# A change to a kernel

A Trainium2 kernel in raw Bass. Each change is traced through the code before it is run; then its result is given, and at the end why.

## The kernel

This version passes the check below. Parts that the changes do not touch are left out, as marked.

~~~python
import math
from contextlib import ExitStack
from dataclasses import dataclass, replace
import concourse.bass as bass
from concourse import mybir
F32 = mybir.dt.float32
F16 = mybir.dt.float16
BF16 = mybir.dt.bfloat16
U8 = mybir.dt.uint8
U16 = mybir.dt.uint16
I32 = mybir.dt.int32
ACT = mybir.ActivationFunctionType
ALU = mybir.AluOpType
AX = mybir.AxisListType
P = 128
BANK = 512
EPS = 1e-5
@dataclass
class Step:
    kind: str
    u: int = 0
    m: int = 0
# ... lines 23 to 37 left out
    def last(self):
        return self.hi == self.n
FILLS = {
# ... lines 41 to 52 left out
    def __init__(self):
        self.mm = self.act = self.dve = self.turn = 0
        self.held = [(0, 0)] * 8
    def lay(self, s, ring):
        n, helped, alone = FILLS[s.kind]
        s.lo, s.hi, s.n = 0, n, n
        s.bank = ring[self.turn % len(ring)]
        self.turn += 1
        s.free_act, s.free_dve = self.held[s.bank]
        add_act, add_dve = helped if s.on_act else alone
        self.mm, self.act, self.dve = self.mm + 1, self.act + add_act, self.dve + add_dve
        s.mm, s.act, s.dve, s.hi_dve = self.mm, self.act, self.dve, self.dve - 1
        self.held[s.bank] = (self.act if add_act else 0, self.dve if add_dve else 0)
def build(nc, x, wq, bq, wk, bk, wv, bv, wo_t, bo, k0, k1, k2, s0, s1, s2, out):
    batches, seq, dim = x.shape
# ... lines 68 to 73 left out
    kd = dim // P
# ... lines 75 to 79 left out
    per_bank = BANK // dim
# ... lines 81 to 83 left out
    SAFE_SCORE = 60.0
    score_scale = float(hd) ** -0.5
    SAFE_NORMS = 0.98 * SAFE_SCORE * 2.0 / score_scale
    QK_SCALE = 1024.0
    RING = 4
    PROBS = 16
    GROUP = 4
    STEP_BANKS = 2 * GROUP
    groups = batches * qblocks * heads // GROUP
    group_steps = key_tiles // 2
    att_steps = groups * group_steps
    block_groups = heads // GROUP
    O_ZEROED = 1
    SCORES = [0, 1, 2, 3]
    O_BANKS = [4, 5]
    SHARED = [6, 7]
    def projections(u):
        return [Step("qk", u, n) for n in range(2 * kd)] + [Step("v", u, m) for m in range(2)]
    def norm_turn(kind, u):
        steps = [Step("norm", u, kind), Step("xn", u, kind)]
        if kind == 1 or u:
            steps += [Step("split", u, kind), Step("flip", u, kind)]
        return steps
    def turns(kind, u):
        return [Step(kind, u, k) for k in range(kd)]
    def from_attention(u):
        return ([Step("fetch", u, half) for half in range(kd)],
                [Step("heads", u, c) for c in range(kd * tpb)], [Step("out", u, m) for m in range(2)])
    def layers(u, ahead, behind):
        steps, divide, project = [], [], []
        after = behind is not None and behind < blocks
# ... lines 115 to 123 left out
        first = 4 if u < blocks else 2
# ... lines 125 to 154 left out
        if ahead is not None:
            steps += [Step("l1", ahead, m) for m in range(2)]
            steps += [Step("l1", ahead, m) for m in range(2, kh)]
        return steps + [Step("load", u + RING - 1)]
    side = norm_turn(0, 0) + [Step("w0", 0, 0)] + turns("turn_x", 0) + [Step("w0", 0, 1), Step("w0", 0, 2), Step("w1")]
    side += [Step("l1", 0, m) for m in range(kh)]
    for u in range(2 * blocks):
        side += layers(u, u + 1 if u + 1 < 2 * blocks else None, u - 1 if 0 < u <= blocks + 1 else None)
    side = [s for s in side if s.kind != "load" or s.u < 2 * blocks]
    ahead_of_attention = [s.kind in FILLS for s in side[:[(s.kind, s.u) for s in side].index(("l2", qblocks + 1))]]
    in_turn = SCORES + SHARED + O_BANKS[1:]
    WHOLE = [in_turn[(i - sum(ahead_of_attention)) % len(in_turn)] for i in range(len(in_turn))]
# ... lines 167 to 169 left out
    def lay(s, ring, on_act):
        s.on_act = on_act
        if s.kind in FILLS:
            numbers.lay(s, ring)
        find[s.kind, s.u, s.m] = s
        work.append(s)
    while not (side[0].kind == "l2" and side[0].u == qblocks + 1):
        lay(side.pop(0), WHOLE, True)
    GAP = {"l1": 4, "l2": 4, "l3": 8, "qk": 1, "v": 2, "out": 2}
    o_left = numbers.held[O_BANKS[1]]
    LONG = {"norm": 1.0, "xn": 0.3, "split": 0.4, "flip": 1.0, "merge": 0.4, "heads": 0.26, "peak": 0.3}
    waiting, held, moves, loaded_in_parts = [], [], [], []
    def lay_idle(n):
        while side and side[0].kind not in GAP:
            s = side.pop(0)
            if s.kind == "fetch":
                held.append(s)
            elif s.kind == "load":
                loaded_in_parts.append(s.u)
                moves.extend(Step("load", s.u, part) for part in range(tpb))
            elif s.kind in LONG:
                waiting.append(s)
# ... lines 192 to 195 left out
    def lay_fetch():
        s = held.pop(0)
        lay(s, SHARED, False)
        before = sum(f.kind == "part" for f in moves)
        moves[before:before] = [Step("part", s.u, s.m, lo=part) for part in range(2 * FETCH_PARTS)]
    def lay_move(after):
        s = moves.pop(0)
        s.after = after
        work.append(s)
    def lay_long(most):
        def unfetched(s):
            return s.kind == "heads" and any(
                f.kind != "load" and (f.u, f.m) <= (s.u, s.m // tpb) for f in held + moves)
        while waiting and LONG[waiting[0].kind] <= most and not unfetched(waiting[0]):
            most -= LONG[waiting[0].kind]
            lay(waiting.pop(0), SHARED, False)
    def lay_pair(slots, narrow=False):
        s, t = side[0], side[1]
        if not s.n:
            for bank in (s, t):
                bank.on_act = bank is t and t.kind in ("l1", "l2", "qk")
                numbers.lay(bank, SHARED)
                find[bank.kind, bank.u, bank.m] = bank
            s.hi = 0
        lo, s.hi = s.hi, s.hi + slots
        work.append(replace(s, lo=lo, hi=s.hi, n=2 * s.n, mate=t, narrow=narrow))
        if s.hi == 2 * s.n:
            s.lo, s.hi = 0, s.n
            work.append(replace(t, lo=t.n, hi=t.n))
            del side[0:2]
    KEY_PARTS = 4
    GROUP_SCORES = group_steps * STEP_BANKS // 2
    KEY_TURNS = [5 * k // 2 for k in range(2 * (KEY_PARTS + 1))]
    MOVE_TURNS = [turn + 1 for turn in KEY_TURNS] + [25, 27, 29, 31]
    FETCH_PARTS = 2
    scores_left = [numbers.held[bank] for bank in SCORES]
    def lay_score(no, narrow=False):
        n, pair = divmod(no, STEP_BANKS // 2)
        if pair == 0:
            work.append(Step("att", n))
        if no % GROUP_SCORES in KEY_TURNS and no // GROUP_SCORES + 1 < groups:
            work.append(Step("keys", no // GROUP_SCORES + 1, KEY_TURNS.index(no % GROUP_SCORES)))
        elif no % GROUP_SCORES in MOVE_TURNS and moves:
            lay_move(no)
        work.append(Step("score", n, pair, narrow=narrow))
    def lay_values(tile):
        work.append(Step("values", tile // 2, tile % 2))
    def lay_turn(n):
        lay_idle(n)
        if side[0].kind != "l2":
            lay_long(math.inf)
        else:
            lay_long(1.0)
    def lay_column():
        if side[0].kind in ("sq", "range"):
            lay(side.pop(0), SHARED, False)
    lay_score(0)
    lay_score(1)
    lay_turn(0)
    lay_pair(5)
    lay_score(2)
    lay_pair(5)
    lay_score(3)
    lay_pair(6)
    def lay_one_step(n):
        lay_turn(n)
        gap = GAP[side[0].kind]
        for pair in range(2):
            lay_pair(gap, True)
            lay_score(4 * n + pair, True)
        for tile in range(2):
            lay_values(2 * (n - 1) + tile)
            lay_score(4 * n + 2 + tile, True)
    def lay_two_steps(n):
        lay_turn(n)
        gap, narrow = GAP[side[0].kind], side[0].kind != "l3"
        for pair in range(4):
            lay_pair(gap, narrow)
            lay_score(4 * n + pair, narrow)
        if side[0].kind == "l2" and side[0].n:
            lay_long(1.0)
        for tile in range(4):
            lay_values(2 * (n - 1) + tile)
            if tile == 2:
                lay_column()
            if n + 1 < att_steps:
                lay_score(4 * n + 4 + tile, True)
    for n in range(1, att_steps, 2):
        if side[0].kind == "l1" and n + 1 < att_steps:
            lay_one_step(n)
            lay_one_step(n + 1)
        else:
            lay_two_steps(n)
        if (n + 1) % group_steps == 0 and n + 1 < att_steps:
            work.append(Step("o", n // group_steps))
        if n == group_steps * (groups // 2) - 7:
            assert ("v", blocks - 1, 1) in find
    work.append(Step("o", groups - 1))
    while held:
        lay_fetch()
    while moves:
        lay_move(0)
    lay_long(math.inf)
    if side[0].n:
        lay_pair(2 * side[0].n - side[0].hi)
    work.append(Step("att_end"))
    tail_at = len(work)
    TAIL = SCORES + SHARED + O_BANKS[1:]
    numbers.turn = 0
    numbers.held[O_BANKS[1]] = (0, 0)
    while side:
        s = side.pop(0)
        lay(s, TAIL, True)
        if s.kind in FILLS and s.bank == O_BANKS[1] and s.free_act == s.free_dve == 0:
            s.free_o = O_ZEROED + groups
    done_fast = (numbers.mm, numbers.act, numbers.dve)
    again_a, again_b = len(work), 0
    redo = 2 * blocks
    for i in range(blocks):
        if i + 1 < RING:
            lay(Step("load", redo + i), WHOLE, True)
    for i in range(blocks):
        u = redo + i
        for s in norm_turn(1, u) + [Step("merge", u)] + [Step("gqk", u, n) for n in range(2 * kd)] + [
                Step("v", u, 0), Step("v", u, 1)]:
            lay(s, WHOLE, True)
        lay(Step("load", u + RING - 1), WHOLE, True)
    again_b = len(work)
    done_inputs = (numbers.mm, numbers.act, numbers.dve)
    redo_out = redo + blocks
    for i in range(blocks):
        u = redo_out + i
        fetch, divide, project = from_attention(u)
        for s in fetch + divide + project + norm_turn(2, u) + [Step("l1", u, m) for m in range(kh)] + [
                Step("l2", u, m) for m in range(kh)] + [Step("l3", u, t) for t in range(tpb // per_bank)]:
            lay(s, WHOLE, True)
        if u + RING - 1 < redo_out + blocks:
            lay(Step("load", u + RING - 1), WHOLE, True)
    def block_of(u):
        return u % blocks
    changes_before, changes = {}, 0
    for s in work:
        if s.mate and s.last():
            changes_before[s.mm] = changes
            changes += 4 if s.kind == "l3" else 2
    norm_no, place, read_before, last_read = {}, {}, {}, find["l1", 0, kh - 1].mm
    for s in work:
        if s.kind == "norm":
            norm_no[s.u, s.m] = len(norm_no)
            place[s.u, s.m] = 0 if s.m == 1 or s.u == 0 else 1
            if place[s.u, s.m]:
                read_before[s.u], last_read = last_read, find["l1", s.u, kh - 1].mm
    flip_no = {(s.u, s.m): no for no, s in enumerate(s for s in work if s.kind == "flip")}
    merge_no = {u: no for no, u in enumerate(s.u for s in work if s.kind == "merge")}
    splits_before, squares_read, splits, last_qk = {}, {}, 0, None
    for s in work:
        if s.kind == "split":
            squares_read[s.u, s.m] = find["sq", last_qk, 0].mm if last_qk is not None else 0
            splits += 1
        elif s.kind == "qk" and s.last() and s.m >= 2:
            splits_before[s.u, s.m], last_qk = splits, s.u
    stores, last_norm = {}, {}
    for s in work:
        if s.kind == "l3":
            stores[s.u] = 1
        if s.kind == "norm":
            last_norm[s.u] = norm_no[s.u, s.m]
    def stores_until(u):
        return 32 * sum(stores.get(v, 0) for v in range(u % RING, u + 1, RING))
    with ExitStack() as ctx:
        def sb(name, shape, dt):
            return ctx.enter_context(nc.sbuf_tensor(name, shape, dt))
        def sem(name):
            return ctx.enter_context(nc.semaphore(name))
        pe, dve, act, pool, sp = nc.tensor, nc.vector, nc.scalar, nc.gpsimd, nc.sync
        psum = ctx.enter_context(nc.psum_tensor("psum", [P, 8, BANK], F32))
        x_sb = sb("x_sb", [P, RING, tpb, dim], F32)
        v_sb = sb("v_sb", [P, tokens // P, heads, va], F32)
        w0 = sb("w0", [P, kd, hidden], F16)
        w1 = sb("w1", [P, kh, hidden], F16)
        w2 = sb("w2", [P, kh, dim], F16)
        wq_sb = sb("wq_sb", [P, kd, dim], F32)
        wk_sb = sb("wk_sb", [P, kd, dim], F32)
        wv_sb = sb("wv_sb", [P, kd, dim], F32)
        wo_sb = sb("wo_sb", [P, kd, dim], F32)
        bq_sb = sb("bq_sb", [P, kd], F32)
        bk_sb = sb("bk_sb", [P, kd], F32)
        bv_sb = sb("bv_sb", [P, dim], F32)
        bo_sb = sb("bo_sb", [P, dim], F32)
        h0_hi = sb("h0_hi", [P, kh, BANK], F16)
        h0_lo = sb("h0_lo", [P, kh, BANK], F16)
        h1_hi = sb("h1_hi", [P, kh, BANK], F16)
        h1_lo = sb("h1_lo", [P, kh, BANK], F16)
        prob = sb("prob", [P, PROBS, BANK], F32)
        q_st = sb("q_st", [P, 4, BANK], F16)
        k_st = sb("k_st", [P, 4, seq], F16)
        xn = sb("xn", [P, 2, tpb, dim], F32)
        xs = sb("xs", [P, 2, kd, tpb, P], F16)
        at = sb("at", [P, kd, BANK], F32)
        piece = sb("piece", [P, 2 * kd, 2, BANK], F16)
        square = sb("square", [P, 2, BANK], BF16)
        att_t = sb("att_t", [P, kd, BANK], F32)
        den_t = sb("den_t", [P, kd, BANK], F32)
        o_sb = sb("o_sb", [P, 2, BANK], F32)
# ... lines 400 to 411 left out
        table = sb("table", [1, 2], F32)
        xt = xn[:, 1].rearrange("p t d -> p (t d)").bitcast(F16).rearrange("p (h k t) -> p h k t", h=2, k=kd)
        row_words = xn[:, 0].rearrange("p t d -> p (t d)").bitcast(U16).rearrange("p (t k d w) -> p w k t d", k=kd, d=P, w=2)
        turned = xn[:, 0].rearrange("p t d -> p (t d)").bitcast(U16).rearrange("p (w k t) -> p w k t", w=2, k=kd)
        at_words = at[:].rearrange("p k t -> p (k t)").bitcast(U16).rearrange("p (k t w) -> p w k t", k=kd, w=2)
        raw_words = prob[:].rearrange("p s c -> p (s c)")
        n0, n1, n2 = 2 * kd * hidden // 4, kh * hidden // 4, kh * dim // 4
        assert n0 + n1 + n2 <= PROBS * BANK
        k0_raw = raw_words[:, 0:n0].bitcast(U8).rearrange("p (k n) -> p k n", k=2 * kd)
        k1_raw = raw_words[:, n0:n0 + n1].bitcast(U8).rearrange("p (k n) -> p k n", k=kh)
        k2_raw = raw_words[:, n0 + n1:n0 + n1 + n2].bitcast(U8).rearrange("p (k n) -> p k n", k=kh)
        def internal(name, shape, dt):
            return nc.dram_tensor(name, shape, dt, kind="Internal").ap()
        x1_dram = internal("x1_rows", (tokens, dim), F32)
        q_dram = internal("q_halves", (dim, 2, 2, tokens), F16)
        k_dram = internal("k_halves", (dim, 2, tokens), F16)
        att_dram = internal("att_rows", (dim, tokens), F32)
        den_dram = internal("den_rows", (heads, tokens), F32)
        max_dram = internal("max_rows", (batches * heads, seq), F32)
        gqk_dram = internal("qk_rows", (2, dim, tokens), F32)
        x_in = [sem(f"x_in{i}") for i in range(RING)]
        x_out = [sem(f"x_out{i}") for i in range(RING)]
# ... lines 434 to 443 left out
        w0_done, w1_act, w1_dve, w2_done, qk_scaled = (
            sem(n) for n in ("w0_done", "w1_act", "w1_dve", "w2_done", "qk_scaled"))
        mm_done, act_done, dve_done = sem("mm_done"), sem("act_done"), sem("dve_done")
        ln, ln_x, split, flipped, merged, squared, peaked, bo_added, halves = (
            sem(n) for n in ("ln", "ln_x", "split", "flipped", "merged", "squared", "peaked", "bo_added", "halves"))
        qk_sem, exp_sem, pv_sem = sem("qk"), sem("exp"), sem("pv")
        o_half, o_copied, den_inv, att_ready = sem("o_half"), sem("o_copied"), sem("den_inv"), sem("att_ready")
        g_zero, g_in, g_pe, g_max, g_mout, g_mrow, g_exp, g_pv, g_o = (
            sem(n) for n in ("g_zero", "g_in", "g_pe", "g_max", "g_mout", "g_mrow", "g_exp", "g_pv", "g_o"))
        g_out = [sem(f"g_out{n}") for n in range(2)]
        CONSTS = 6
        IDENT = 3
        FACTOR0, SCALARS = 4, 10
        WEIGHTS_IN = 16 * 10
        LN_STEPS = 2 * tpb + 13
        STAGE = 16 * 2 * (KEY_PARTS + 1)
        O_MOVE = 16 * 2 * GROUP
# ... lines 461 to 464 left out
        def pieces_out(m, n):
            return 16 * n * (2 - m % 2)
        def wait_hi(engine, s):
            if s.on_act:
                engine.wait_ge(act_done, s.act)
            else:
                engine.wait_ge(dve_done, s.hi_dve)
        def x_loads(u):
            return sum(tpb if v in loaded_in_parts else 1 for v in range(u % RING, u + 1, RING) if v)
        def load_x(u):
            i = block_of(u)
            ts = slice(i * tpb, (i + 1) * tpb)
            sp.dma_start(x_sb[:, u % RING], (x_tiles if u < blocks else x1_tiles)[:, ts, :]).then_inc(x_in[u % RING], 16)
        def load_x_part(u, t):
            i = block_of(u)
            sp.dma_start(x_sb[:, u % RING, t, :], (x_tiles if u < blocks else x1_tiles)[:, i * tpb + t, :]
                         ).then_inc(x_in[u % RING], 16)
        def load_x0(queue, t):
            queue.dma_start(x_sb[:, 0, t, :], x_tiles[:, t, :]).then_inc(x0_in[t], 16)
        def act_loads():
            for t in range(1, tpb, 2):
                load_x0(act, t)
            for k in range(kd):
                act.dma_start(k0_raw[:, k::kd, :], k0.rearrange("(h k p) n -> p k h n", p=P, k=kd)[:, k]
                              ).then_inc(k0_in[k], 16)
        def sp_loads():
# ... lines 491 to 499 left out
            for dst, src in ((wq_sb, wq), (wk_sb, wk), (wv_sb, wv), (wo_sb, wo_t)):
                sp.dma_start(dst[:], src.rearrange("(k p) n -> p k n", p=P)).then_inc(weights_in, 16)
            for dst, src in ((bq_sb, bq), (bk_sb, bk)):
                for k in range(kd):
                    sp.dma_start(dst[:, k:k + 1], src[k * hpt:(k + 1) * hpt].rearrange("h a e -> (h e) a")
                                 ).then_inc(weights_in, 16)
            sp.dma_start(bv_sb[:], bv.rearrange("h a e -> a (h e)").broadcast_to((P, dim))).then_inc(weights_in, 16)
            sp.dma_start(bo_sb[:], bo.rearrange("(a n) -> a n", a=1).broadcast_to((P, dim))).then_inc(weights_in, 16)
            for u in range(1, RING - 1):
                load_x(u)
        def pool_constants():
# ... lines 511 to 524 left out
            pool.wait_ge(w1_dve, kh // 2)
            pool.tensor_scalar(w2[:], k2_raw, 2.0, -1.0, ALU.mult, ALU.add).then_inc(w2_done, 1)
            pool.wait_ge(weights_in, WEIGHTS_IN)
            for w in (wq_sb, wk_sb, bq_sb, bk_sb):
# ... lines 529 to 548 left out
        def dve_w0(m):
            cols = slice(*((0, hidden // 4), (hidden // 4, hidden // 2), (hidden // 2, hidden))[m])
            for k in range(kd):
                dve.wait_ge(k0_in[k], 16)
                dve.tensor_tensor(w0[:, k, cols], k0_raw[:, k, cols], k0_raw[:, kd + k, cols], ALU.subtract
                                  ).then_inc(w0_done, 1)
        def dve_w1():
            dve.wait_ge(scal_done, SCALARS)
            for k in range(1, kh, 2):
                dve.wait_ge(k1_in[k // 2], 16)
                dve.tensor_scalar(w1[:, k, :], k1_raw[:, k, :], scal[:, 13:14], scal[:, 14:15], ALU.mult, ALU.add
                                  ).then_inc(w1_dve, 1)
        def act_w1():
            act.wait_ge(scal_done, SCALARS)
            for k in range(0, kh, 2):
                act.wait_ge(k1_in[k // 2], 16)
                act.activation(w1[:, k, :], k1_raw[:, k, :], ACT.Identity, scale=scal[:, 13:14], bias=scal[:, 14:15]
                               ).then_inc(w1_act, 1)
        def pe_steps(steps):
            for s in steps:
# ... lines 569 to 574 left out
                elif s.kind == "att_end":
                    pe.wait_ge(exp_sem, exp_no(STEP_BANKS * att_steps - 1))
                elif s.mate:
                    pe_pair(s)
# ... lines 579 to 584 left out
        def pe_warm_up(n):
            for _ in range(n):
                pe.matmul(psum[:, find["turn_x", 0, 0].bank, 0:P], ident[:], ident[:], start=True, stop=True)
        def pe_factors():
            pe.wait_ge(consts, IDENT)
            pe_warm_up(8)
            pe.wait_ge(scal_in, 16 * 3)
            pe.matmul(psum[:, find["turn_x", 0, 1].bank, 0:3], ident[0:1, 0:1].broadcast_to((1, P)), scal[0:1, 0:3], start=True, stop=True
                      ).then_inc(factors, 1)
        def act_factors():
            act.wait_ge(factors, 1)
            act.activation(scal[:, 0:3], psum[:, find["turn_x", 0, 1].bank, 0:3], ACT.Copy).then_inc(factors, 1)
        def pe_turn_first():
            pe_warm_up(6)
            pe.wait_ge(factors, 2)
            for t in range(tpb):
                pe.wait_ge(ln_x, t + 1)
                for k in range(kd):
                    mm = pe.transpose(psum[:, find["turn_x", 0, k].bank, t * P:(t + 1) * P], xn[:, 0, t, k * P:(k + 1) * P],
                                      ident[:])
                    if t == tpb - 1:
                        mm.then_inc(mm_done, 1)
        def pe_fill(s):
            u, m, bank = s.u, s.m, s.bank
# ... lines 609 to 615 left out
            for j in range(s.lo, s.hi):
                if s.kind == "l1":
                    half, k = divmod(j, kd)
                    if u and m == 0 and j == 0:
# ... lines 620 to 627 left out
                    if u == 0 and m == 0 and half == 1:
                        pe.wait_ge(dve_done, find["turn_x", u, k].dve)
                    mm = pe.matmul(psum[:, bank, :], w0[:, k, m * P:(m + 1) * P], xt[:, half, k, :],
                                   start=(j == 0), stop=(j == s.n - 1))
                elif s.kind == "l2":
                    half, k = divmod(j, kh)
                    if m == 0 and half == 0:
                        wait_hi(pe, find["l1", u, k])
                        if u == 0 and k % 2 == 0:
                            pe.wait_ge(w1_act, k // 2 + 1)
                        if u == 0 and k % 2 == 1:
                            pe.wait_ge(w1_dve, k // 2 + 1)
                    if m == 0 and half == 1:
                        pe.wait_ge(dve_done, find["l1", u, k].dve)
                    mm = pe.matmul(psum[:, bank, :], w1[:, k, m * P:(m + 1) * P], (h0_hi, h0_lo)[half][:, k, :],
                                   start=(j == 0), stop=(j == s.n - 1))
                elif s.kind == "l3":
                    t, jj = divmod(j, 2 * kh)
                    half, k = divmod(jj, kh)
                    if m == 0 and t == 0 and half == 0:
                        wait_hi(pe, find["l2", u, k])
                        if u == 0:
                            pe.wait_ge(w2_done, 1)
                    if m == 0 and t == 0 and half == 1:
                        pe.wait_ge(dve_done, find["l2", u, k].dve)
                    tile = m * per_bank + t
                    mm = pe.matmul(psum[:, bank, t * dim:(t + 1) * dim], (h1_hi, h1_lo)[half][:, k, tile * P:(tile + 1) * P],
                                   w2[:, k, :], start=(jj == 0), stop=(jj == 2 * kh - 1))
                elif s.kind in ("qk", "gqk"):
                    if m == 0 and j == 0:
                        pe.wait_ge(merged, 2 * (merge_no[u] + 1))
                        pe.wait_ge(qk_scaled, 4)
                    w, half = (wq_sb, wk_sb)[m % 2], m // 2
                    mm = pe.matmul(psum[:, bank, :], w[:, j, half * P:(half + 1) * P], at[:, j, :],
                                   start=(j == 0), stop=(j == kd - 1))
                elif s.kind == "sq":
                    pe.wait_ge(squared, 2 * kd * u + j + 1)
                    pe.wait_ge(consts, CONSTS)
                    mm = pe.matmul(psum[32 * j:32 * j + 32, bank, :], head_ones[:], squares(j), start=True, stop=True)
                elif s.kind in ("v", "out"):
                    t, k = divmod(j, kd)
                    tile = m * per_bank + t
                    if s.kind == "out" and j == 0:
                        pe.wait_ge(att_ready, ready_after(u, m))
                    src, w = (at, wv_sb) if s.kind == "v" else (att_t, wo_sb)
                    mm = pe.matmul(psum[:, bank, t * dim:(t + 1) * dim], src[:, k, tile * P:(tile + 1) * P],
                                   w[:, k, :], start=(k == 0), stop=(k == kd - 1))
                elif s.kind == "range":
                    pe.wait_ge(peaked, 1)
                    mm = pe.transpose(psum[0:1, bank, 0:P], peak[:], ident[:])
            if s.last():
                mm.then_inc(mm_done, 1)
        def out_no(u):
            return u - blocks if u < redo else u - redo_out + blocks
        def ready_after(u, m):
            return 2 * tpb * out_no(u) + tpb + per_bank * (m + 1)
        def columns_of(narrow):
            width = P // 4 if narrow else P
            return [slice(c, c + width) for c in range(0, P, width)]
        def pe_pair(s):
            u, n = s.u, s.mate.n
            if s.lo == 0:
                for bank in (s, s.mate):
                    if bank.free_act:
                        pe.wait_ge(act_done, bank.free_act)
                    if bank.free_dve:
                        pe.wait_ge(dve_done, bank.free_dve)
            length = n // 2 if s.kind == "l3" else n
            for i in range(s.lo, s.hi):
                part, turned = (i // (2 * length), i // length % 2) if s.kind == "l3" else (0, i // length)
                j = i % length
                if turned and j == 0:
                    pe.wait_ge(halves, changes_before[s.mm] + 2 * (part + 1))
                term, k = divmod(j, length // 2) if s.kind in ("l1", "l2", "l3") else (0, j)
                column = part
                if s.kind in ("v", "out"):
                    column, k = divmod(j, kd)
                if not turned:
                    if s.kind == "l1" and s.m == 0 and i == 0:
                        pe.wait_ge(flipped, 16 * (flip_no[u, 0 if u < blocks else 2] + 1))
                    elif s.kind == "l2" and s.m == 0 or s.kind == "l3" and part == 0:
                        before = find["l1" if s.kind == "l2" else "l2", u, k]
                        if term == 0:
                            wait_hi(pe, before)
                        else:
                            pe.wait_ge(dve_done, before.dve)
                    elif s.kind == "qk" and s.m == 0 and i == 0:
                        pe.wait_ge(merged, 2 * (merge_no[u] + 1))
                        pe.wait_ge(qk_scaled, 4)
                    elif s.kind == "out" and i == 0:
                        pe.wait_ge(att_ready, ready_after(u, 1))
                for bank, first in ((s, 0), (s.mate, 1)):
                    r, m = (first + turned + part) % 2, bank.m
                    rows, cols = slice(64 * r, 64 * r + 64), slice(m * P, (m + 1) * P)
                    wide = slice(0, BANK)
                    if s.kind == "l1":
                        w, a = w0[rows, k, cols], xt[rows, term, k, :]
                    elif s.kind == "l2":
                        w, a = w1[rows, k, cols], (h0_hi, h0_lo)[term][rows, k, :]
                    elif s.kind == "qk":
                        w, a = (wq_sb, wk_sb)[m % 2][rows, k, m // 2 * P:(m // 2 + 1) * P], at[rows, k, :]
                    else:
                        tile = m * per_bank + column
                        src, wide_w = {"l3": ((h1_hi, h1_lo)[term], w2), "v": (at, wv_sb), "out": (att_t, wo_sb)}[s.kind]
                        wide = slice(column * dim, (column + 1) * dim)
                        w, a = src[rows, k, tile * P:(tile + 1) * P], wide_w[rows, k, :]
                    for c in columns_of(s.narrow):
                        mm = pe.matmul(psum[c, bank.bank, wide], w[:, c], a,
                                       start=(turned == 0 and j == 0), stop=(turned == 1 and j == length - 1))
                    if i == 2 * n - 1:
                        mm.then_inc(mm_done, 1)
                    elif not turned and j == length - 1:
                        mm.then_inc(halves, 1)
        def pe_scores(n, pair, narrow):
            g, tp = divmod(n, group_steps)
            t = 2 * tp + pair // 2
            slot = g % 2 * 2 + pair % 2
            h = STEP_BANKS * n + 2 * pair
            if h < len(SCORES):
                for act_left, dve_left in scores_left[h:h + 2]:
                    pe.wait_ge(act_done, act_left)
                    pe.wait_ge(dve_done, dve_left)
            else:
                pe.wait_ge(exp_sem, exp_no(h + 1 - len(SCORES)))
            for r in range(2):
                rows = slice(64 * r, 64 * r + 64)
                for c in columns_of(narrow):
                    mm = pe.matmul(psum[c, SCORES[(h + r) % len(SCORES)], :], k_st[rows, slot, t * P:(t + 1) * P][:, c],
                                   q_st[rows, slot, :], start=True, stop=True)
            mm.then_inc(qk_sem, 1)
        def pe_values(n, tile):
            g, tp = divmod(n, group_steps)
            b, g4 = g // (qblocks * block_groups), g % block_groups
            t = 2 * tp + tile
            if n == 0 and tile == 0:
                pe.wait_ge(act_done, o_left[0])
                pe.wait_ge(dve_done, o_left[1])
            if t == 0:
                pe.wait_ge(o_copied, O_ZEROED + g)
                pe.wait_ge(dve_done, find["v", (b + 1) * qblocks - 1, 1].dve)
            for j in range(GROUP):
                h = STEP_BANKS * n + GROUP * tile + j
                if j % 2 == 0:
                    pe.wait_ge(exp_sem, exp_no(h))
                for r in range(2):
                    rows = slice(64 * r, 64 * r + 64)
                    mm = pe.matmul(psum[32 * j:32 * j + va, O_BANKS[r], :],
                                   v_sb[rows, b * key_tiles + t, GROUP * g4 + j, :], prob[rows, h % PROBS, :],
                                   start=(t == 0), stop=(t == key_tiles - 1))
            mm.then_inc(pv_sem, 1)
        def pe_attention(n):
            if n % group_steps == 0:
                g = n // group_steps
                pe.wait_ge(staged[g % 2], STAGE * (g // 2 + 1))
        def act_steps(steps):
            for s in steps:
                u, m, bank = s.u, s.m, s.bank
                if s.kind == "score":
                    act_exps(STEP_BANKS * s.u + 2 * s.m)
                elif s.kind == "w1":
                    act_w1()
                elif not s.on_act or s.kind not in FILLS or not s.last():
                    continue
                elif s.kind == "turn_x":
                    act.wait_ge(mm_done, s.mm)
                    act.wait_ge(scal_done, FACTOR0)
                    act.activation(xt[:, 0, m, :], psum[:, bank, :], ACT.Identity, scale=scal[:, 12:13]).then_inc(act_done, 1)
                elif s.kind in ("l1", "l2"):
                    hi = (h0_hi if s.kind == "l1" else h1_hi)[:, m, :]
                    act.wait_ge(mm_done, s.mm)
                    act.activation(hi, psum[:, bank, :], ACT.Relu).then_inc(act_done, 1)
                elif s.kind == "qk":
                    act.wait_ge(qk_scaled, 4)
                    act.wait_ge(mm_done, s.mm)
                    if u:
                        act.wait_ge(piece_out[m], pieces_out(m, u))
                    bias = (bq_sb, bk_sb)[m % 2][:, m // 2:m // 2 + 1]
                    act.activation(piece[:, m, 0, :], psum[:, bank, :], ACT.Identity, bias=bias).then_inc(act_done, 1)
                elif s.kind == "gqk":
                    act.wait_ge(mm_done, s.mm)
                    if u > redo:
                        act.wait_ge(piece_out[m], pieces_out(m, blocks) + 16 * (u - redo))
# ... lines 810 to 813 left out
        def exp_no(h):
            return h // 2 + 1
        def act_exps(h):
            act.wait_ge(qk_sem, h // 2 + 1)
            if h >= PROBS:
                act.wait_ge(pv_sem, (h - PROBS) // GROUP + 1)
            bank, to = SCORES[h % len(SCORES)], h % PROBS
            act.activation(prob[:, to:to + 2, :], psum[:, bank:bank + 2, :], ACT.Exp,
                           scale=score_scale / QK_SCALE ** 2).then_inc(exp_sem, 1)
        def dve_steps(steps):
            for s in steps:
# ... lines 825 to 837 left out
                elif s.kind == "peak":
                    dve_peak()
                elif s.kind == "w0":
                    dve_w0(m)
                elif s.kind == "w1":
                    dve_w1()
                elif s.kind not in FILLS or not s.last():
                    continue
                elif s.kind == "turn_x":
                    dve.wait_ge(act_done, s.act)
                    dve.scalar_tensor_tensor(xt[:, 1, m, :], psum[:, bank, :], scal[:, 12:13], xt[:, 0, m, :], ALU.mult,
                                             ALU.subtract).then_inc(dve_done, 1)
                elif s.kind in ("l1", "l2"):
                    hi, lo = (h0_hi, h0_lo) if s.kind == "l1" else (h1_hi, h1_lo)
                    if s.on_act:
                        dve.wait_ge(act_done, s.act)
                    else:
                        dve.wait_ge(mm_done, s.mm)
                        dve.tensor_scalar(hi[:, m, :], psum[:, bank, :], 0.0, None, ALU.max).then_inc(dve_done, 1)
                        dve.wait_ge(dve_done, s.hi_dve)
                    dve.scalar_tensor_tensor(lo[:, m, :], psum[:, bank, :], 0.0, hi[:, m, :], ALU.max, ALU.subtract
                                             ).then_inc(dve_done, 1)
                elif s.kind == "l3":
                    xs = x_sb[:, u % RING, m * per_bank:(m + 1) * per_bank, :].rearrange("p a b -> p (a b)")
                    dve.wait_ge(mm_done, s.mm)
                    dve.scalar_tensor_tensor(xs, psum[:, bank, :], out_factor, xs, ALU.mult, ALU.add).then_inc(dve_done, 1)
                elif s.kind == "qk":
# ... lines 865 to 868 left out
                    else:
                        dve.wait_ge(mm_done, s.mm)
                        dve.wait_ge(piece_out[m], pieces_out(m, u))
                        dve.tensor_scalar(piece[:, m, 0, :], psum[:, bank, :], bias, None, ALU.add).then_inc(dve_done, 1)
# ... lines 873 to 875 left out
                elif s.kind == "sq":
                    dve.wait_ge(mm_done, s.mm)
                    dve.reduce_max(norms[:, u:u + 1], psum[:, bank, :], AX.X).then_inc(dve_done, 1)
                elif s.kind == "v":
                    dve.wait_ge(mm_done, s.mm)
                    for t in range(per_bank):
                        dve.tensor_tensor(v_sb[:, block_of(u) * tpb + m * per_bank + t, :, 0:hd],
                                          psum[:, bank, t * dim:(t + 1) * dim].rearrange("p (h e) -> p h e", e=hd),
                                          bv_sb[:].rearrange("p (h e) -> p h e", e=hd), ALU.add).then_inc(dve_done, 1)
                elif s.kind == "out":
                    xs = x_sb[:, u % RING, m * per_bank:(m + 1) * per_bank, :].rearrange("p a b -> p (a b)")
                    dve.wait_ge(bo_added, out_no(u) + 1)
                    dve.wait_ge(mm_done, s.mm)
                    dve.tensor_tensor(xs, psum[:, bank, :], xs, ALU.add).then_inc(dve_done, 1)
                elif s.kind == "range":
                    dve_range(s)
        def dve_norm(s):
# ... lines 893 to 896 left out
            elif s.m == 1 and u < blocks:
                dve.wait_ge(dve_done, find["l3", u, 1].dve)
            elif u:
                dve.wait_ge(x_in[u % RING], 16 * x_loads(u))
# ... lines 901 to 928 left out
        def dve_xn(s):
            u, n = s.u, norm_no[s.u, s.m]
            dve.wait_ge(ln, LN_STEPS * (n + 1) - 1)
            if place[u, s.m]:
                dve.wait_ge(mm_done, read_before[u])
            elif u and merge_no[u]:
                dve.wait_ge(merged, 2 * merge_no[u])
            elif s.m == 1:
                dve.wait_ge(mm_done, find["turn_x", 0, kd - 1].mm)
            for t in range(tpb):
                dve.tensor_scalar(xn[:, place[u, s.m], t, :], x_sb[:, u % RING, t, :], moment[:, n % 2, t, 0:1],
                                  rstd[:, n % 2, t:t + 1], ALU.subtract, ALU.mult).then_inc(ln_x, 1)
        def dve_split(s):
            no = flip_no[s.u, s.m]
            dve.wait_ge(ln_x, tpb * (norm_no[s.u, s.m] + 1))
            if no:
                dve.wait_ge(flipped, 16 * no)
            if squares_read[s.u, s.m]:
                dve.wait_ge(mm_done, squares_read[s.u, s.m])
            if s.m == 1:
                for w in range(2):
                    dve.tensor_copy(xs[:, w].bitcast(U16), row_words[:, w]).then_inc(split, 1)
            else:
                rows = xn[:, 1].rearrange("p t (k d) -> p k t d", k=kd)
                dve.tensor_copy(xs[:, 0], rows).then_inc(split, 1)
                dve.wait_ge(split, 2 * no + 1)
                dve.tensor_tensor(xs[:, 1], rows, xs[:, 0], ALU.subtract).then_inc(split, 1)
        def dve_merge(s):
            no = merge_no[s.u]
            dve.wait_ge(flipped, 16 * (flip_no[s.u, 1] + 1))
            if no:
                before = s.u - 1 if s.u != redo else blocks - 1
                dve.wait_ge(mm_done, find["v", before, 1].mm)
            for w in range(2):
                dve.tensor_copy(at_words[:, w], turned[:, w]).then_inc(merged, 1)
        def dve_heads(s):
            half, c = divmod(s.m, tpb)
            no = out_no(s.u)
            cols = slice(c * P, (c + 1) * P)
            dve.wait_ge(att_in[half], 16 * 2 * FETCH_PARTS * (no + 1))
            dve.reciprocal(den_t[:, half, cols], den_t[:, half, cols]).then_inc(den_inv, 1)
            dve.wait_ge(den_inv, 2 * tpb * no + s.m + 1)
            dve.tensor_tensor(att_t[:, half, cols], att_t[:, half, cols], den_t[:, half, cols], ALU.mult
                              ).then_inc(att_ready, 1)
        def dve_o(g):
            dve.wait_ge(pv_sem, key_tiles * (g + 1))
            if g >= 2:
                dve.wait_ge(o_out[g % 2], O_MOVE * (g // 2))
            dve.tensor_copy(o_sb[:, g % 2, :], psum[:, O_BANKS[0], :]).then_inc(o_half, 1)
            dve.wait_ge(o_half, g + 1)
            dve.tensor_tensor(o_sb[:, g % 2, :], psum[:, O_BANKS[1], :], o_sb[:, g % 2, :], ALU.add).then_inc(o_copied, 1)
        def dve_peak():
            dve.wait_ge(dve_done, find["sq", blocks - 1, 0].dve)
            dve.reduce_max(peak[:], norms[:], AX.X).then_inc(peaked, 1)
        def dve_range(s):
            row = square[0:1].rearrange("p s c -> p (s c)").bitcast(F32)[:, 0:P]
            both = row.rearrange("p (a q h) -> p a q h", a=kd, q=2)
            dve.wait_ge(mm_done, s.mm)
            dve.tensor_copy(row, psum[0:1, s.bank, 0:P]).then_inc(dve_done, 1)
            dve.wait_ge(dve_done, s.dve - 4)
# ... lines 989 to 996 left out
        def squares(m):
            return square[:, m, :] if m < 2 else xs[:, 0].bitcast(BF16).rearrange("p k t d -> p k (t d)")[:, m - 2, :]
        def pool_steps(steps):
            for s in steps:
                u, m = s.u, s.m
                if s.kind == "qk" and s.last():
# ... lines 1003 to 1005 left out
                    elif u:
                        pool.wait_ge(mm_done, find["sq", u - 1, 0].mm)
                    pool.tensor_tensor(squares(m), piece[:, m, 0, :], piece[:, m, 0, :], ALU.mult
                                       ).then_inc(squared, 1)
                elif s.kind == "fetch" and m == 0:
                    pool.wait_ge(x_in[u % RING], 16 * x_loads(u))
                    pool.tensor_tensor(x_sb[:, u % RING], x_sb[:, u % RING],
                                       bo_sb[:].unsqueeze(1).broadcast_to((P, tpb, dim)), ALU.add).then_inc(bo_added, 1)
        def sp_steps(steps):
            for s in steps:
# ... lines 1016 to 1062 left out
                elif s.kind == "l3":
                    ts = slice(block_of(u) * tpb + m * per_bank, block_of(u) * tpb + (m + 1) * per_bank)
                    sp.wait_ge(dve_done, s.dve)
                    sp.dma_start((x1_tiles if u < blocks else out_tiles)[:, ts, :],
                                 x_sb[:, u % RING, m * per_bank:(m + 1) * per_bank, :]).then_inc(x_out[u % RING], 16)
        def sp_free_x(u):
            old = u - RING
            if old >= 0:
                if stores_until(old):
                    sp.wait_ge(x_out[old % RING], stores_until(old))
                sp.wait_ge(ln_x, tpb * (last_norm[old] + 1))
            if u >= blocks:
                i = block_of(u)
                sp.wait_ge(x_out[i % RING], stores_until(i))
        def sp_keys(g, no):
            b, g4 = g // (qblocks * block_groups), g % block_groups
            qb = g // block_groups
# ... lines 1080 to 1082 left out
            if g and GROUP_SCORES * (g - 1) + KEY_TURNS[no]:
                sp.wait_ge(qk_sem, GROUP_SCORES * (g - 1) + KEY_TURNS[no])
            keys = slice(b * seq, (b + 1) * seq)
            queries = slice(qb * BANK, (qb + 1) * BANK)
# ... lines 1087 to 1089 left out
            if part < KEY_PARTS:
                rows = 4 * hd // KEY_PARTS
                k_rows = k_dram[dims, :, keys].rearrange("d c t -> (d c) t")[part * rows:(part + 1) * rows, :]
                sp.dma_start(k_st[2 * rows * part:2 * rows * (part + 1), slot, :],
                             k_rows.unsqueeze(1).broadcast_to((rows, 2, seq))).then_inc(staged[g % 2], 16)
            else:
                sp.dma_start(q_st[:, slot, :], q_dram[dims, :, :, queries].rearrange("d k c t -> (d k c) t")
                             ).then_inc(staged[g % 2], 16)
        def sp_o(g):
            qb, g4 = divmod(g, block_groups)
            cols = slice(qb * BANK, (qb + 1) * BANK)
            sp.wait_ge(o_copied, O_ZEROED + g + 1)
            for j in range(GROUP):
                h = GROUP * g4 + j
                sp.dma_start(att_dram[h * hd:(h + 1) * hd, cols], o_sb[32 * j:32 * j + hd, g % 2, :]
                             ).then_inc(o_out[g % 2], 16)
                sp.dma_start(den_dram[h:h + 1, cols], o_sb[32 * j + hd:32 * j + va, g % 2, :]).then_inc(o_out[g % 2], 16)
        def sp_fetch(u, half):
            i, no = block_of(u), out_no(u)
            if u < redo:
                g = i * block_groups + 2 * half
                for n in range(2):
                    sp.wait_ge(o_out[n], O_MOVE * (g // 2 + 1))
            else:
                for n in range(2):
                    sp.wait_ge(g_out[n], 16 * heads * qblocks * batches)
            if no:
                before = find["out", u - 1 if u != redo_out else redo - 1, 1]
                sp.wait_ge(mm_done, before.mm)
        def sp_fetch_part(u, half, part):
            i, hs = block_of(u), P // hd // FETCH_PARTS
            cols = slice(i * BANK, (i + 1) * BANK)
            rows = slice(part // 2 * hs * hd, (part // 2 + 1) * hs * hd)
            row = half * P + part // 2 * hs * hd
            if part % 2 == 0:
                sp.dma_start(att_t[rows, half, :], att_dram[row:row + hs * hd, cols]).then_inc(att_in[half], 16)
            else:
                sp.dma_start(den_t[rows, half, :], den_dram[row // hd:row // hd + hs, cols].unsqueeze(1).broadcast_to(
                    (hs, hd, BANK))).then_inc(att_in[half], 16)
# ... lines 1129 to 1136 left out
        G_IN = 16 * 2
        G_PE = key_tiles + 1 + key_tiles * qblocks
        G_MAX = key_tiles + 1
        def g_piece(m):
            return prob[:, m, :]
        def sp_maxima():
            for n, (b, h) in enumerate(all_heads):
                keys, hrows = slice(b * seq, (b + 1) * seq), slice(h * hd, (h + 1) * hd)
                if n == 0:
                    for m in range(2 * kd):
                        sp.wait_ge(piece_out[m], pieces_out(m, blocks) + 16 * blocks)
                    sp.wait_ge(mm_done, done_inputs[0])
                else:
                    sp.wait_ge(g_pe, G_PE * n)
# ... lines 1151 to 1156 left out
                for qb in range(qblocks):
                    cols = slice(b * seq + qb * BANK, b * seq + (qb + 1) * BANK)
                    sp.wait_ge(g_o, n * qblocks + qb + 1)
                    sp.dma_start(att_dram[hrows, cols], go[0:hd, qb % 2, :]).then_inc(g_out[qb % 2], 16)
                    sp.dma_start(den_dram[h:h + 1, cols], go[hd:va, qb % 2, :]).then_inc(g_out[qb % 2], 16)
        def pe_maxima():
            for n, (b, h) in enumerate(all_heads):
# ... lines 1164 to 1189 left out
        def pe_maxima_values(n, b, h, qb, t):
            e = (n * qblocks + qb) * key_tiles + t
            pe.wait_ge(g_exp, e + 1)
            if t == 0 and n * qblocks + qb >= 2:
                pe.wait_ge(g_o, n * qblocks + qb - 1)
            pe.matmul(psum[0:va, 4 + qb % 2, :], v_sb[:, b * key_tiles + t, h, :], gp[:, e % 4, :],
                      start=(t == 0), stop=(t == key_tiles - 1)).then_inc(g_pv, 1)
        def act_maxima():
            for n in range(len(all_heads)):
                for qb in range(qblocks):
                    for t in range(key_tiles):
                        e = (n * qblocks + qb) * key_tiles + t
                        act.wait_ge(g_pe, G_PE * n + key_tiles + 1 + qb * key_tiles + t + 1)
                        if e >= 4:
                            act.wait_ge(g_pv, e - 3)
                        act.activation(gp[:, e % 4, :], psum[:, t % 2, :], ACT.Exp,
                                       scale=score_scale / QK_SCALE ** 2).then_inc(g_exp, 1)
        def dve_maxima():
            for n in range(len(all_heads)):
                if n:
                    dve.wait_ge(g_pe, G_PE * n)
                else:
                    dve.wait_ge(mm_done, done_inputs[0])
                    for m in range(2 * kd):
                        dve.wait_ge(piece_out[m], pieces_out(m, blocks) + 16 * blocks)
# ... lines 1215 to 1243 left out
        for engine in (pe, act, dve, pool, sp):
# ... lines 1245 to 1254 left out
        with nc.If(out_of_range > 0):
            for engine in (pe, act, dve, pool, sp):
                engine.wait_ge(mm_done, done_fast[0])
                engine.wait_ge(act_done, done_fast[1])
                engine.wait_ge(dve_done, done_fast[2])
# ... lines 1260 to 1282 left out
def kernel(**inputs):
# ... lines 1284 to 1286 left out
    def features_first(w):
        return np.ascontiguousarray(np.asarray(w).transpose(1, 0, 2)).reshape(w.shape[1], -1)
# ... lines 1289 to 1300 left out
    args = [nc.dram_tensor(n, v.shape, mybir.dt.from_np(v.dtype), kind="ExternalInput").ap()
            for n, v in arrays.items()]
    shape = a["attn_x"].shape
    result = nc.dram_tensor("out_y", shape, F32, kind="ExternalOutput").ap()
# ... lines 1305 to 1308 left out
~~~

## The check

Each version is built for the chip and then run in the instruction-level simulator with its race detector on. The run must end, and the outputs must be finite and agree with the reference within bounds. A version can fail by a data race, a semaphore race, a deadlock, NaN or inf, wrong values, a read of memory that it has not written, or a refusal by the build. The simulator fills memory that was never written with NaN and refuses most reads of bytes that still belong to an earlier tile. The race detector takes semaphore waits and drains, with what follows from them, as order. Queue order serves between TensorE's matmuls and transposes, except in the row-tile case below; on another engine it does not order a compute instruction's write after an earlier compute instruction's read, whatever the distance. It also counts as data races, when nothing orders them, two engines on one PSUM bank and 32-partition quadrant, reads included; two matmuls from different row tiles of one tiling mode into one bank and quadrant; and two Pool instructions in which different Q7 cores both read or both write the same 16 partitions, the cores being counted from each operand's start partition. A wait on an engine's compute instruction covers its earlier compute instructions. Most reads of SBUF or PSUM bytes last written under another tensor's name are refused, padding included.

## Change 1, to the kernel above

~~~diff
--- before.py
+++ after.py
@@ -337,7 +337,7 @@
     for s in work:
         if s.mate and s.last():
             changes_before[s.mm] = changes
-            changes += 4 if s.kind == "l3" else 2
+            changes += 2 if s.kind == "l2" else 4
     norm_no, place, read_before, last_read = {}, {}, {}, find["l1", 0, kh - 1].mm
     for s in work:
         if s.kind == "norm":
@@ -696,12 +696,15 @@
             for i in range(s.lo, s.hi):
                 part, turned = (i // (2 * length), i // length % 2) if s.kind == "l3" else (0, i // length)
                 j = i % length
-                if turned and j == 0:
-                    pe.wait_ge(halves, changes_before[s.mm] + 2 * (part + 1))
                 term, k = divmod(j, length // 2) if s.kind in ("l1", "l2", "l3") else (0, j)
                 column = part
                 if s.kind in ("v", "out"):
                     column, k = divmod(j, kd)
+                spans, ends, first_change = [slice(0, BANK)], j == length - 1, j == 0
+                if s.kind in ("l1", "qk") and (turned and j == 0 or not turned and j == length - 1):
+                    spans = [slice(0, BANK // 2), slice(BANK // 2, BANK)]
+                elif s.kind in ("v", "out"):
+                    ends, first_change = k == kd - 1, k == 0
                 if not turned:
                     if s.kind == "l1" and s.m == 0 and i == 0:
                         pe.wait_ge(flipped, 16 * (flip_no[u, 0 if u < blocks else 2] + 1))
@@ -716,28 +719,31 @@
                         pe.wait_ge(qk_scaled, 4)
                     elif s.kind == "out" and i == 0:
                         pe.wait_ge(att_ready, ready_after(u, 1))
-                for bank, first in ((s, 0), (s.mate, 1)):
-                    r, m = (first + turned + part) % 2, bank.m
-                    rows, cols = slice(64 * r, 64 * r + 64), slice(m * P, (m + 1) * P)
-                    wide = slice(0, BANK)
-                    if s.kind == "l1":
-                        w, a = w0[rows, k, cols], xt[rows, term, k, :]
-                    elif s.kind == "l2":
-                        w, a = w1[rows, k, cols], (h0_hi, h0_lo)[term][rows, k, :]
-                    elif s.kind == "qk":
-                        w, a = (wq_sb, wk_sb)[m % 2][rows, k, m // 2 * P:(m // 2 + 1) * P], at[rows, k, :]
-                    else:
-                        tile = m * per_bank + column
-                        src, wide_w = {"l3": ((h1_hi, h1_lo)[term], w2), "v": (at, wv_sb), "out": (att_t, wo_sb)}[s.kind]
-                        wide = slice(column * dim, (column + 1) * dim)
-                        w, a = src[rows, k, tile * P:(tile + 1) * P], wide_w[rows, k, :]
-                    for c in columns_of(s.narrow):
-                        mm = pe.matmul(psum[c, bank.bank, wide], w[:, c], a,
-                                       start=(turned == 0 and j == 0), stop=(turned == 1 and j == length - 1))
-                    if i == 2 * n - 1:
-                        mm.then_inc(mm_done, 1)
-                    elif not turned and j == length - 1:
-                        mm.then_inc(halves, 1)
+                for no, span in enumerate(spans):
+                    if turned and first_change:
+                        pe.wait_ge(halves, changes_before[s.mm] + 2 * (column + no + 1))
+                    for bank, first in ((s, 0), (s.mate, 1)):
+                        r, m = (first + turned + part) % 2, bank.m
+                        rows, cols = slice(64 * r, 64 * r + 64), slice(m * P, (m + 1) * P)
+                        wide = span
+                        if s.kind == "l1":
+                            w, a = w0[rows, k, cols], xt[rows, term, k, span]
+                        elif s.kind == "l2":
+                            w, a = w1[rows, k, cols], (h0_hi, h0_lo)[term][rows, k, :]
+                        elif s.kind == "qk":
+                            w, a = (wq_sb, wk_sb)[m % 2][rows, k, m // 2 * P:(m // 2 + 1) * P], at[rows, k, span]
+                        else:
+                            tile = m * per_bank + column
+                            src, wide_w = {"l3": ((h1_hi, h1_lo)[term], w2), "v": (at, wv_sb), "out": (att_t, wo_sb)}[s.kind]
+                            wide = slice(column * dim, (column + 1) * dim)
+                            w, a = src[rows, k, tile * P:(tile + 1) * P], wide_w[rows, k, :]
+                        for c in columns_of(s.narrow):
+                            mm = pe.matmul(psum[c, bank.bank, wide], w[:, c], a,
+                                           start=(turned == 0 and j == 0), stop=(turned == 1 and j == length - 1))
+                        if i == 2 * n - 1:
+                            mm.then_inc(mm_done, 1)
+                        elif not turned and ends:
+                            mm.then_inc(halves, 1)
         def pe_scores(n, pair, narrow):
             g, tp = divmod(n, group_steps)
             t = 2 * tp + pair // 2
~~~

### Trace

1. The hunks, in order.
- Hunk 1: the per-pair count of `halves` increments added to `changes` goes from 4 for l3 and 2 otherwise to 2 for l2 and 4 otherwise.
- Hunk 2: the wait on `halves` at `turned and j == 0` is removed. `spans`, `ends` and `first_change` are added. l1 and qk split into columns 0:256 and 256:512 at the last unturned slot and the first turned slot. v and out take `ends = k == kd - 1` and `first_change = k == 0`.
- Hunk 3: a loop over `spans` wraps the two banks (SHARED, 6 and 7). It holds the new `halves` wait and slices `xt`, `at` and the PSUM output by `span`. `start`, `stop` and the `mm_done` condition keep their text.

2. Sizes. FILLS and the dimension lines are left out. From `pe_fill`: l1 has n = 2·kd, qk has n = kd, v and out have n = per_bank·kd. `lay_two_steps` calls `lay_pair(gap)` four times. GAP qk = 1 gives 4 slots = 2n, so n = 2 and kd = 2; `2 * tpb * no` in `dve_heads` against `kd * tpb` chunks agrees. Then dim = 256 and per_bank = 2. v and out: n = 4, 8 slots, 4 × 2. l1: n = 4, 8 slots; `lay_one_step` gives 2 × 4. l3: n = 32, 64 slots, length 16. l2: n = 16.

3. Does the increment count of `halves` match `changes`? Write C for `changes_before[s.mm]`.
- l2: one span, `ends` at j = 15 unturned, two banks, 2 increments.
- l3: two parts with 2 each, 4.
- l1: j = 3 unturned, two spans × two banks, 4.
- qk: j = 1 unturned, two spans × two banks, 4.
- v, out: `ends` at k = 1, so j = 1 and j = 3, two banks each, 4.
Every count equals the new constant. The waits are C+2 and C+4 for l1, qk (no = 0, 1), v and out (column = 0, 1); C+2 for l2; C+2 then C+4 for l3 as before. Each value is reached by matmuls issued earlier on the same queue, so `halves` cannot hang.

4. Does `mm_done` still count once per bank? The condition is `i == 2 * n - 1`, a turned slot with j = length − 1. A turned slot splits only at j = 0. For qk length is 2 and the last slot is i = 3, j = 1; for l1 it is i = 7, j = 3. Both have one span, so two increments per pair remain and `s.mm` values hold.

5. Do the `start` flags survive the split? `start=(turned == 0 and j == 0)`. The unturned split falls at j = length − 1, which is 1 for qk and 3 for l1, never 0. So `start` stays on a full-width matmul per quadrant. The Trainium skill, PSUM — Partial Sum Buffer, states that a matmul without `first_mm` adds where the bit is set. After j = 0 all 512 columns are set, so the half-width matmuls add correctly. For v and out, j = 0 clears the bank's bits, column 1 overwrites at j = 2, and the turned slots add. The sums are right when ordered.

6. Operands. `xt[rows, term, k, span]` and `at[rows, k, span]` are contiguous 256-element slices of operands already read at full width, and the output `psum[c, bank.bank, span]` has matching width. No new name or buffer is read, and the shapes are legal.

7. Row tiles. `r = (first + turned + part) % 2`, with part = 0 for every kind but l3. Bank s takes rows 0:64 while unturned and rows 64:128 once turned; the mate takes the reverse. The removed wait was the only order between the two row tiles of one bank: C+2 came from the last unturned matmul into each bank. The same skill page says different row tiles may not access one bank at once, that software must synchronise them, and that guarding goes by bank × quadrant, not by address. The check counts such a pair as a data race and does not take queue order across row tiles. The question is whether the first new wait covers every unturned write into the bank.

8. l1 by hand, banks A = s.bank and B = mate.
- i = 0, 1, 2: A rows 0:64 and B rows 64:128, columns 0:512.
- i = 3, span 0: A rows 0:64 columns 0:256, `halves` C+1; B rows 64:128, C+2.
- i = 3, span 1: A rows 0:64 columns 256:512, C+3; B, C+4.
- i = 4, no = 0: `pe.wait_ge(halves, changes_before[s.mm] + 2 * (column + no + 1))` waits for C+2. Then A rows 64:128 columns 0:256 is issued.
The wait for C+2 covers the span 0 matmuls and everything earlier. It does not cover the span 1 matmul into A from rows 0:64, which carries C+3. So A receives rows 0:64 (columns 256:512) and rows 64:128 (columns 0:256) with no semaphore order. Both use a 64-row tile, and both write the same quadrants: all four, or one by one through `columns_of`. The wait for C+4 comes only after those matmuls. Disjoint columns do not separate them under the rule of step 7.

9. Can another wait close the gap? Slot i = 4 starts a new `lay_pair` call, and `lay_score(4 * n + pair, ...)` lies between. `pe_scores` waits `exp_sem` for `exp_no(h + 1 - len(SCORES))`, which follows from the `qk_sem` increment of the score pair two back. That score was issued before this `lay_pair` began, so it covers none of i = 0..3. The score's own `qk_sem` increment comes after i = 3, but TensorE does not wait on it before i = 4. `pe_attention` waits `staged`, a DMA count. `pe_steps` is partly left out. The printed lines give no order.

10. qk by hand. i = 1 (j = 1) splits and posts C+1..C+4. A score step follows. At i = 2 the wait is C+2, then A rows 64:128 columns 0:256 is issued. The `exp_sem` wait between them reaches the score laid two earlier, before i = 1, so the C+3 matmul stays unordered in the same way.

11. v and out by hand. i = 0, 1 write column 0 (C+1, C+2 at i = 1). i = 2, 3 write column 1 (C+3, C+4 at i = 3). i = 4 waits C+2 and writes A columns 0:256 from rows 64:128. With gap 2, score steps lie after i = 1 and after i = 3. The wait in the second one reaches a score issued before i = 2. So i = 2, 3 into A from rows 0:64 are unordered against i = 4. The C+4 wait arrives at i = 6.

12. l2 and l3. l2 waits C+2 at j = 0 of the turned half, after both increments at j = 15, so the wait covers all unturned writes. l3 keeps `2 * (part + 1)` since column = part and no = 0. The first pair, `lay_pair(5)`, is l2 and is unchanged in behaviour.

13. Semaphore race on `halves`? All increments come from TensorE matmuls, and the Trainium skill, TensorE: Matmul & The Clock Gate, states that matmuls finish in program order. Each waited value therefore names one increment.

14. Weighing. Counts, flags and operands hold, so no hang, refusal or wrong sum is expected ahead of the conflict. The missing order of steps 8, 10 and 11 is structural and present on every schedule. The first paired l1, qk, v or out step inside attention should be reported as two row tiles writing one SHARED bank and quadrant without order. The forecast is a data race.

Verdict before the run: it fails with a data race (chance of passing: 6 in 100).

### Result

The version failed with a data race.

~~~text
PsumBankConflict: PSUM bank conflict (core 0): PE WRITE(psum) and the earlier PE WRITE(psum) both use PSUM bank 6, partitions 0-31, and nothing orders them: the earlier instruction is PE instruction #3160 and engine PE is only synchronized with PE instructions through #3159. PSUM collision: two Tensor Engine matmuls from different row tiles (stationary operands at SBUF partitions 0 and 64, tiling mode 64x32) write the same PSUM bank quadrant (partitions 0-31 and 0-31) without ordering. The PE array runs different row tiles of one tiling mode concurrently; on trn2 this is NRT error 1004 (PSUM_COLLISION) at 4 or more fp32 columns per matmul and silently wrong sums at 1-2 columns.
Prior Instruction I-3957 :  PE Matmult out=[dt.float32@psum_set+3328:[[4096, 32], [1, 256]]] in=[dt.float32@at_set+768:[[1024, 64], [1, 256]], dt.float32@wq_sb_set+256:[[512, 64], [1, 32]]] start_tensor_calc=False stop_tensor_calc=False tile_size=(64, 32) tile_position=(0, 0) 
Current Instruction I-3975 :  PE Matmult wait:S[halves]>=14 out=[dt.float32@psum_set+3072:[[4096, 32], [1, 256]]] in=[dt.float32@at_set+65536:[[1024, 64], [1, 256]], dt.float32@wq_sb_set+32768:[[512, 64], [1, 32]]] start_tensor_calc=False stop_tensor_calc=False tile_size=(64, 32) tile_position=(64, 0) 
~~~

## Trying a fix

Step 10 found it: I-3957 is the qk matmul into bank 6, columns 256:512, rows 0:64, posting up to C+3. I-3975 waits only for 14, C+2, so #3160 stays uncovered. Each bank needs a wait for its last unturned write; step 11's v and out share the slip.

~~~diff
--- before.py
+++ after.py
@@ -701,9 +701,9 @@
                 if s.kind in ("v", "out"):
                     column, k = divmod(j, kd)
-                spans, ends, first_change = [slice(0, BANK)], j == length - 1, j == 0
+                spans, ends = [slice(0, BANK)], j == length - 1
                 if s.kind in ("l1", "qk") and (turned and j == 0 or not turned and j == length - 1):
                     spans = [slice(0, BANK // 2), slice(BANK // 2, BANK)]
                 elif s.kind in ("v", "out"):
-                    ends, first_change = k == kd - 1, k == 0
+                    ends = k == kd - 1
                 if not turned:
                     if s.kind == "l1" and s.m == 0 and i == 0:
@@ -720,8 +720,14 @@
                     elif s.kind == "out" and i == 0:
                         pe.wait_ge(att_ready, ready_after(u, 1))
-                for no, span in enumerate(spans):
-                    if turned and first_change:
-                        pe.wait_ge(halves, changes_before[s.mm] + 2 * (column + no + 1))
-                    for bank, first in ((s, 0), (s.mate, 1)):
+                for bank, first in ((s, 0), (s.mate, 1)):
+                    if turned and j == 0:
+                        if s.kind in ("l1", "qk"):
+                            reached = 2 * (first + 1)
+                        elif s.kind in ("v", "out"):
+                            reached = 3 + first
+                        else:
+                            reached = 2 * (part + 1)
+                        pe.wait_ge(halves, changes_before[s.mm] + reached)
+                    for span in spans:
                         r, m = (first + turned + part) % 2, bank.m
                         rows, cols = slice(64 * r, 64 * r + 64), slice(m * P, (m + 1) * P)
~~~

For l1 and qk the first bank now posts C+1 and C+2, its mate C+3 and C+4, so waits for C+2 and C+4 cover each bank's unturned writes. For v and out, C+3 and C+4 do. The increment total stays 4, and l2 and l3 keep their waits. The new risk is a first-bank wait with later increments outstanding; they follow the counted ones, and the message shows such a wait accepted. A pass is likely. Chance of passing: 90 in 100.

The patched version passed the check.

The run confirms the patch as a whole under the check; it was not run on a chip. The fault is cured: each bank's first turned matmul follows its unturned ones, and in l1, qk, v and out the mate's last ones may still be open at the first bank's wait. Overlap by columns is given up, so `spans` no longer serves the handoff. The l1, v and out waits were not tested alone. "posting up to C+3": I-3957 posts nothing itself; the last matmul of its `for c` loop posts C+3.

## Why change 1 failed

The rule comes from the message and from the Trainium skill, PSUM — Partial Sum Buffer: different row tiles of one tiling mode need software order per bank and quadrant, and disjoint columns do not separate them. Before the change, one wait covered the last unturned matmul into each of the two banks.

On a chip, overlap of such writes gives error 1004 by both sources. Whether these two overlap, with 15 matmuls issued between them, is not run.

The trace in hindsight. Steps 7 and 10 decide the case and hold.

The message confirms the sizes that step 2 inferred around left-out lines: `at` has row step 1024 and `wq_sb` 512, so kd = 2 and dim = 256. It also settles that the partly left-out `pe_steps` adds no covering wait for qk.

The l1, v and out gaps of steps 8 and 11 are not reported in the message, and the patched version mends them together with qk, so no run shows them alone. Step 14's "first paired" step cannot be confirmed, since the pairs behind the base of 12 are ordered in `layers`, partly left out.

To carry over. When a wait between two row tiles writing one PSUM bank is split by columns, check that the first wait still covers the last matmul of the earlier row tile into that bank and quadrant, whichever columns it writes.
